# A change to a kernel

A Trainium2 kernel in raw Bass. Each change is traced through the code before it is run; then its result is given, and at the end why.

## The inputs

From the reference program:

~~~python
kernel_name = 'mk_perceiver_d1_seqx_r2_40a6de'
~~~

The reference program's inputs, by name, type and shape:

~~~text
x: float32 [4, 128, 512]
ctx_1024: float32 [4, 2048, 512]
L0_xattn_Wq: float32 [512, 512]
L0_xattn_bq: float32 [512]
L0_xattn_Wk: float32 [512, 512]
L0_xattn_bk: float32 [512]
L0_xattn_Wv: float32 [512, 512]
L0_xattn_bv: float32 [512]
L0_xattn_Wo: float32 [512, 512]
L0_xattn_bo: float32 [512]
L0_attn_Wq: float32 [512, 512]
L0_attn_Wk: float32 [512, 512]
L0_attn_Wv: float32 [512, 512]
L0_attn_Eq: float32 [129, 32]
L0_attn_Ek: float32 [129, 32]
L0_attn_Ev: float32 [129, 32]
L0_ffn_Wq: float32 [512, 512]
L0_ffn_bq: float32 [512]
L0_ffn_Wk: float32 [512, 512]
L0_ffn_bk: float32 [512]
L0_ffn_Wv: float32 [512, 512]
L0_ffn_bv: float32 [512]
L0_ffn_Wp: float32 [512, 512]
L0_ffn_bp: float32 [512]
L0_ffn_Wr: float32 [15, 512]
L0_ffn_br: float32 [15]
L0_ffn_Ws: float32 [2, 512]
L0_ffn_bs: float32 [2]
L0_ffn_temperature: float32 [16, 1, 1]
L0_ffn_query_embedding: float32 [16, 1, 32]
~~~

## The kernel

This version passes the check below. Parts that the changes do not touch are left out, as marked.

~~~python
from contextlib import ExitStack
import concourse.bass as bass
import numpy as np
from concourse import mybir
F32 = mybir.dt.float32
F32R = mybir.dt.float32r
ACT = mybir.ActivationFunctionType
ALU = mybir.AluOpType
AX = mybir.AxisListType
P = 128
B = 4
D = 512
C = D // P
H = 16
HD = D // H
J = P // HD
# ... lines 17 to 22 left out
LB = 16
LG = P // LB
WIN = P + LB - 1
ROWS = J * WIN
RUN = ROWS - LB + 1
PITCH = ROWS + LB + 4
GROUP = B * LB * PITCH - LB
SIDE = B * LB
# ... lines 31 to 33 left out
SCALE = float(HD) ** -0.5
def program(nc, a, out):
    with ExitStack() as ctx:
# ... lines 37 to 47 left out
        blocks = sb("blocks", [P, G, J, P])
# ... lines 49 to 66 left out
        ev_rel = extra[:, :].rearrange("p (l d) -> p l d", d=HD)
# ... lines 68 to 71 left out
        tab = sb("tab", [P, 3, 2 * P])
# ... lines 73 to 82 left out
        w_gate = sb("w_gate", [P, C, HD])
# ... lines 84 to 88 left out
        ps = ctx.enter_context(nc.psum_tensor("ps", [P, 8, 512], F32))
# ... lines 90 to 129 left out
        y_ln0, y_ln = v_buf[:, 1], v_buf[:, 0]
        def ln_bank(k, b):
            return (b, LN_BANKS[b], (4, 5, 6, 0)[b])[k]
        def ln_source(k, b):
            return (x_res[:, b, :], ps[:, OUT_BANKS[b], :], ps[:, b, :])[k]
        wq_raw, wk_raw, wv_raw = (half(0, 16 * n, 16 * n + 16) for n in range(3))
        pos_w = tab[:, 2, :]
        k_lb = v_buf[:, 0].rearrange("p b n -> p (b n)").rearrange("p (h l b) -> p h l b", h=C, b=B)
        q_lb = k_t[:, :, :].rearrange("p h (l b) -> p h l b", b=B)
        def q_rows(hg):
            spare, at = (extra, B * ROWS) if hg < 2 else (flat, 6 * B * ROWS)
# ... lines 141 to 146 stand in the diff
        ring = blocks[:, :].rearrange("p g j q -> p (g j q)")
        flat = s_buf[:, :, :, :].rearrange("p n h q -> p (n h q)")
        def staged(n):
            base = (n + 2) % SLOTS * SLOT
            return ring[:, base:base + 2 * ROWS].rearrange("p (g j w) -> p g j w", g=2, j=J)
        def slot_landed(engine, *slots):
            for slot in slots:
                n = (slot - 2) % SLOTS
                engine.wait_ge(s[f"rel_out_{n}"], 32 * len(range(n, NROUND, SLOTS)))
        def rows_of(t):
            return t.rearrange("p (b r) -> p b r", b=B)
        def rk_part(u):
            return rows_of(flat[:, u * B * ROWS:(u + 1) * B * ROWS])
        def rq_part(u):
            slot = u % 3
            if slot == 2:
                return rows_of(extra[:, 0:B * ROWS])
            return rows_of(flat[:, (C + slot) * B * ROWS:(C + slot + 1) * B * ROWS])
        def heads(t):
            return t.rearrange("p b (j w) -> p b j w", j=J)[:, :, :, 0:P]
        lg_all = flat[:, 0:G * ROWS].rearrange("p (u b j w) -> p u b j w", u=C, b=B, j=J)[:, :, :, :, 0:P]
        def lg(u):
            return flat[:, u * B * ROWS:(u + 1) * B * ROWS].rearrange("p (n w) -> p n w", w=WIN)[:, :, 0:P]
        ev_rows = v_buf[:, 1]
        def per_head(t, b):
            return t[:, :].rearrange("p (c b j o) -> p b c j o", c=C, b=B, o=1)[:, b].broadcast_to([P, C, J, HD])
        def by_head(t):
            return t.rearrange("p (c j d) -> p c j d", c=C, j=J)
# ... lines 175 to 183 left out
        names = """x_in_0 x_in_1 x_in_2 x_in_3 wq_in wk_in wv_in cols_in bv_in bo_in tab_in ctx_in_0 ctx_in_1 ctx_hi ctx_lo wq_split xq_split wkv_hi wkv_lo wraw_in wodd_in wsplit_hi wsplit_lo wo_lo wq2_lo
# ... lines 185 to 189 left out
            zero_done wkb_ev_in kf_evac kr_evac qr_evac q2_psum q2_evac k2_psum v2_psum v2_evac rel_psum rq_evac rk_evac
# ... lines 191 to 201 left out
        WEIGHTS = [("Wo1", "kv_psum", k_step(T - 1, C - 1) + 1), ("Wk2", "kv_psum", 8 * T), ("Wq2", "wo_psum", B), ("Wv2", "k2_psum", C),
                   ("Wq3", "q2_psum", C), ("Wk3", "v2_psum", B), ("Wv3", "q3_psum", B), ("Wp3", "k3_psum", C)]
        @block.sync
        def _(sp):
            def load(dst, src, name):
                sp.dma_start(dst, src).then_inc(s[name], 16)
            first, rest = slice(0, C // 2), slice(C // 2, C)
# ... lines 209 to 216 left out
            load(tab[:, :, 0:2 * P - 1], a["RelTab"], "tab_in")
# ... lines 218 to 220 left out
            def ctx_load(t):
                if t >= 2:
                    sp.wait_ge(s["ctx_hi"], C * (t - 1))
                    sp.wait_ge(s["ctx_lo"], C * (t - 1))
# ... lines 225 to 229 left out
            load(b_gate[:], a["bg"].partition_broadcast(P), "small_in")
            for t in range(2, T):
                ctx_load(t)
            def weight_load(n):
                if n < 2:
                    sp.wait_ge(s["ctx_hi"], C * (T - 1 + n))
                    sp.wait_ge(s["ctx_lo"], C * (T - 1 + n))
                else:
                    sp.wait_ge(s["wo_lo" if n == 2 else "wsplit_lo"], C if n == 2 else n - 1)
                if n == 3:
                    sp.wait_ge(s["wq2_lo"], 1)
# ... lines 241 to 247 stand in the diff
                    src = staged(n)[side * SIDE:(side + 1) * SIDE]
                    load(dst, src.rearrange("p g j w -> p g (j w)"), f"rel_out_{n % SLOTS}")
            def rel_load(kind, u):
                for n in (4 * u + 2 * kind, 4 * u + 2 * kind + 1):
                    sp.wait_ge(s[f"rel_out_{n % SLOTS}"], 32 * (n // SLOTS + 1))
                first = (u + kind * C) * LG * GROUP + LB - 1
                rows = bass.AP(scratch.tensor, first, [[B * PITCH - 1, P], [PITCH, B], [1, RUN]])
                dst = rk_part(u) if kind else rq_part(u)
                load(dst[:, :, 0:RUN], rows, f"rk_in_{u}" if kind else f"rq_in_{u}")
            for n in range(4):
                weight_load(n)
            for n in range(4):
                rel_store(n)
            for u in range(C):
                if u == 3:
                    sp.wait_ge(s["lg_psum"], 1)
# ... lines 264 to 272 left out
            sp.wait_ge(s["lg_psum"], 3)
            load(ev_rel, a["EvRel"], "wkb_ev_in")
            weight_load(5)
            sp.wait_ge(s["ev2"], 4)
            load(bias3, a["bias3"].rearrange("(o n) e -> o n e", o=1).broadcast_to([P, 3, D]), "ctxb_b3_in")
            weight_load(6)
            weight_load(7)
            for b in range(B):
                sp.wait_ge(s["fin_done"], b + 1)
                sp.dma_start(out[b], x_res[:, b, :]).then_inc(s["out_done"], 16)
            sp.wait_ge(s["out_done"], 16 * B)
        @block.tensor
        def _(pe):
            mm = nc.tensor.matmul
            PARTS = ((0, 0), (0, 1), (1, 0))
            x_parts, w_parts = (x_hi, x_lo), (w_hi, w_lo)
            def transposes(y, k, b):
                pe.wait_ge(s["ln_done"], B * k + b + 1)
                for c in range(C):
                    last = nc.tensor.transpose(ps[:, ln_bank(k, b), c * P:(c + 1) * P], y[:, b, c * P:(c + 1) * P], ident[:])
                last.then_inc(s["tr_done"], 1)
            def proj_t(slot, bank, done, hg, low_ready=None, x_parts=x_parts):
                for n, (u, v) in enumerate(PARTS):
                    if n == 2 and low_ready is not None:
                        pe.wait_ge(s[low_ready[0]], low_ready[1])
                    for c in range(C):
# ... lines 299 to 310 stand in the diff
                    if n == 2 and low_ready is not None:
                        pe.wait_ge(s[low_ready[0]], low_ready[1])
                    for c in range(C):
                        last = mm(ps[:, bank, :], x_parts[u][:, c, b * P:(b + 1) * P], w_parts[v][:, slot, c, :],
                                  start=n + c == 0, stop=n == 2 and c == C - 1)
                last.then_inc(done, 1)
            def residual_in(b):
                if b == 0:
                    pe.wait_ge(s["xb_done"], 1)
                    pe.wait_ge(s["kv_evac"], 8 * T)
                elif b == 1:
                    pe.wait_ge(s["attn_dve"], T + 2)
                mm(ps[:, OUT_BANKS[b], :], ident[:], x_res[:, b, :], start=True, stop=False, skip_group_check=True)
            def out_term(b, c, u, v, last):
                return mm(ps[:, OUT_BANKS[b], :], ctx_parts[1][u][:, c, b * P:(b + 1) * P], w_parts[v][:, 0, c, :],
                          start=False, stop=last, skip_group_check=True)
# ... lines 327 to 343 left out
            def out_proj(slot, bank, done, b, x_parts=x_parts, low_ready=None):
                for n, (u, v) in enumerate(PARTS):
                    if n == 2 and low_ready is not None:
                        pe.wait_ge(s[low_ready], b + 1)
                    for c in range(C):
                        last = mm(ps[:, bank, :], x_parts[u][:, b, c * P:(c + 1) * P], w_parts[v][:, slot, c, :],
                                  start=n + c == 0, stop=n == 2 and c == C - 1)
                last.then_inc(done, 1)
            def weight_ready(n):
                pe.wait_ge(s["wsplit_lo"], n)
            def project_k(t, i, products=slice(0, 3 * C)):
# ... lines 355 to 363 left out
                for n in range(3 * C)[products]:
# ... lines 365 to 367 left out
                    last = mm(ps[:, k_bank(t, i), :], w_parts[v][:, 0, n % C, i * P:(i + 1) * P],
                              ctx_parts[t % 2][u][:, n % C, :], start=n == 0, stop=n == 3 * C - 1, skip_group_check=True)
                if products.stop == 3 * C:
                    last.then_inc(s["kv_psum"], 1)
            def project_v(t, b, products=slice(0, 3 * C)):
# ... lines 373 to 378 left out
                elif (t, b) == (T - 1, 3):
                    pe.wait_ge(s["kv_evac"], v_step(t, 1) + 1)
                elif v_bank(t, b) == 4:
                    pe.wait_ge(s["kv_evac"], v_step(t, b))
                elif v_bank(t, b) == 6:
# ... lines 384 to 386 left out
                for n in range(3 * C)[products]:
                    u, v = PARTS[n // C]
                    last = mm(ps[:, v_bank(t, b), :], ctx_parts[t % 2][u][:, n % C, b * P:(b + 1) * P],
                              w_parts[v][:, 1, n % C, :], start=n == 0, stop=n == 3 * C - 1, skip_group_check=True)
                if products.stop == 3 * C:
                    last.then_inc(s["kv_psum"], 1)
            def score(t, w):
# ... lines 394 to 403 left out
                for b in range(B):
                    for j in range(J):
                        rows, keys = slice(j * HD, (j + 1) * HD), slice(b * P, (b + 1) * P)
                        pair = ps[:, j, :].rearrange("p (i q v) -> p i q v", i=2, v=2)[:, b // 2, :, b % 2]
                        last = mm(pair, k_t[rows, w, keys], q_t[rows, w, keys], start=True, stop=True, skip_group_check=True)
                last.then_inc(s["s_psum"], 1)
            def attend(t, w):
# ... lines 411 to 416 left out
                elif w < 3:
# ... lines 418 to 423 left out
                bank = av_bank(t, w)
                probs = piece(t, 2 * w, 2).rearrange("p e (u i q v) -> p (e u) i q v", u=2, i=2, v=2)
                for b in range(B):
                    for j in range(J):
                        h = w * J + j
                        last = mm(ps[j * HD:(j + 1) * HD, bank, b * P:(b + 1) * P], v_of(t)[:, b, h * HD:(h + 1) * HD],
                                  probs[:, j, b // 2, :, b % 2], start=b == 0 and (opens or t == 0),
                                  stop=opens or t == T - 1, skip_group_check=True)
# ... lines 432 to 434 left out
            def head_sums(n):
                for p in range(n):
                    pe.wait_ge(s["exp_done"], 8 * (T - 1) + p + 1)
                    for u in range(2):
                        last = mm(ps[:, 1, :], ident[:], piece(T - 1, p)[:, 0, u * D:(u + 1) * D], start=p + u == 0,
                                  stop=p == n - 1 and u == 1, skip_group_check=True)
                last.then_inc(s["s_psum"], 1)
            def keep_warm(bank, n):
                for _ in range(n):
                    mm(ps[:, bank, 0:P], ident[:], ident[:], start=True, stop=True, skip_group_check=True)
            def first_keys(k, n):
# ... lines 446 to 449 left out
                elif v:
# ... lines 451 to 453 left out
                for hg in range(C):
                    for c in (2 * k, 2 * k + 1):
                        last = mm(ps[:, k_bank(0, hg), :], w_parts[v][:, 0, c, hg * P:(hg + 1) * P], x_parts[u][:, c, :],
                                  start=(k, n, c) == (0, 0, 0), stop=(k, n, c) == (1, 2, C - 1), skip_group_check=True)
                    if (k, n) == (1, 2):
                        last.then_inc(s["kv_psum"], 1)
            def query(hg, n):
# ... lines 461 to 469 left out
                elif v:
# ... lines 471 to 473 left out
                for c in range(C):
                    last = mm(ps[:, q_bank(hg), :], (wq_hi, wq_lo)[v][:, c, hg * P:(hg + 1) * P], (xq_hi, xq_lo)[u][:, c, :],
                              start=n == 0 and c == 0, stop=n == 2 and c == C - 1, skip_group_check=True)
# ... lines 477 to 493 left out
            mm(ps[:, 0, 0:2 * P - 1], r_all[0:HD, :], pos_w[0:HD, 0:2 * P - 1], start=True,
# ... lines 495 to 497 left out
            def gather(w):
# ... lines 499 to 501 left out
                mm(ps[:, av_bank(T - 2, w), :], ident[:], acc[:, w // 2, :], start=True, stop=False, skip_group_check=True)
# ... lines 503 to 507 left out
            project_v(0, 0, slice(0, AHEAD))
            score(0, C - 1)
            project_v(0, 0, slice(AHEAD, 3 * C))
# ... lines 511 to 514 left out
            for t in range(2, T):
                last_tile = t == T - 1
                project_k(t, 0, slice(0 if t == 2 else AHEAD, 3 * C))
# ... lines 518 to 523 left out
                project_k(t, 2, slice(0, AHEAD))
                score(t, 1)
                project_k(t, 2, slice(AHEAD, 3 * C))
# ... lines 527 to 535 left out
                else:
                    project_k(t + 1, 0, slice(0, AHEAD))
# ... lines 538 to 556 left out
            for w in range(1, C):
                attend(T - 1, w)
            out_rest(0)
            residual_in(1)
            for b in range(1, B):
                out_rest(b)
            for b in range(B):
                transposes(y_ln, 1, b)
                if b == B - 2:
                    pe.wait_ge(s["x1_done"], 2)
                    keep_warm(OUT_BANKS[1], 4)
# ... lines 568 to 602 stand in the diff
                            r = 4 * part + 2 * g + side
# ... lines 604 to 617 stand in the diff
            def logits(u):
                pe.wait_ge(s[f"rq_in_{u}"], 16)
                if u == 0:
                    pe.wait_ge(s["kr_evac"], C)
                else:
                    pe.wait_ge(s["lg_done"], u)
                for j in (0, 2, 3, 1):
                    if u == 0 and j == 1:
                        pe.wait_ge(s["qr_evac"], C)
                    for b in range(B):
                        mm(ps[:, 4 + j, b * P:(b + 1) * P], heads(rq_part(u))[:, b, j, :], ident[:],
                           start=b == 0, stop=False, is_transpose=True, skip_group_check=True)
                for b in range(B):
                    for j in range(J):
                        rows = slice(j * HD, (j + 1) * HD)
                        last = mm(ps[:, 4 + j, b * P:(b + 1) * P], q_rows(u)[rows, b * P:(b + 1) * P],
                                  k_rows(u)[rows, b * P:(b + 1) * P], start=False, stop=True, skip_group_check=True)
                last.then_inc(s["lg_psum"], 1)
            def attention_t(u, batches=range(B)):
# ... lines 637 to 641 left out
                elif u == 2:
                    pe.wait_ge(s["v2_evac"], 3)
                elif u == C - 1:
                    pe.wait_ge(s["lg_done"], C + 1)
                for b in batches:
                    if u in (1, 2):
                        pe.wait_ge(s["at_done"], B * (u - 1) + b + 1)
                        if (u, b) == (1, 1):
                            pe.wait_ge(s["v2_evac"], 2)
                    if u == C - 1:
                        pe.wait_ge(s["exp2"], C + b)
                    for j in range(J):
                        last = nc.tensor.transpose(ps[:, base + b, j * P:(j + 1) * P], lg_all[:, u, b, j, :], ident[:])
# ... lines 655 to 667 stand in the diff
            logits(0)
            for n in range(14, 16):
                relative(n)
            logits(1)
            values2(0, 0)
            attention_t(0)
            logits(2)
            values2(1, 1)
            attention_t(1)
            values2(2, 0)
            logits(3)
            attention_t(2)
            values2(3, 1)
            def attend2(hg):
                for b in range(B):
                    if hg == C - 1:
                        pe.wait_ge(s["at_done"], 3 * B + b + 1)
                    for j in range(J):
                        part = slice((hg * J + j) * HD, (hg * J + j + 1) * HD)
                        last = mm(ps[j * HD:(j + 1) * HD, b, hg * P:(hg + 1) * P], v_buf[:, 1, b, part],
                                  probs_t(hg)[:, b, j, :], start=hg == 0, stop=hg == C - 1, skip_group_check=True)
# ... lines 689 to 698 left out
            def attended_t(b):
                pe.wait_ge(s["av2_evac"], b + 1)
                for hg in range(C):
                    last = mm(ps[:, b, hg * P:(hg + 1) * P], k_t[:, b, hg * P:(hg + 1) * P], ident[:],
                              start=hg == 0, stop=False, is_transpose=True, skip_group_check=True)
                last.then_inc(s["av2_t"], 1)
            pe.wait_ge(s["wkb_ev_in"], 32)
            for bank in range(4):
                if bank == 1:
                    for b in range(B):
                        attended_t(b)
                for n in range(8):
                    for i in range(4):
                        l = i * HD + bank * 8 + n
                        last = mm(ps[i * HD:(i + 1) * HD, 4 + bank, n * 64:(n + 1) * 64], ev_rel[:, l, :],
                                  blocks[:, :, :, l].rearrange("p (u b) j -> p b u j", u=C), start=n == 0, stop=n == 7,
                                  skip_group_check=True)
                last.then_inc(s["ev2"], 1)
            def queries3(b):
                if b == 0:
                    weight_ready(4)
                for n, (u, v) in enumerate(PARTS):
# ... lines 721 to 728 left out
                    for c in range(C):
                        last = mm(ps[:, THIRD_BANKS[b], :], x_parts[u][:, c, b * P:(b + 1) * P], w_parts[v][:, 0, c, :],
                                  start=n + c == 0, stop=n == 2 and c == C - 1, skip_group_check=True)
                last.then_inc(s["q3_psum"], 1)
            def table_values(b):
                pe.wait_ge(s["av2_done"], b + 1)
                pe.wait_ge(s["ev_mul"], b + 1)
                mm(ps[:, b, :], ident[:], ev_rows[:, b, :], start=False, stop=True,
                   skip_group_check=True).then_inc(s["x2_psum"], 1)
            def add_zeros(n):
                for _ in range(n):
                    mm(ps[:, B - 1, 0:P], m_all[:], ident[:], start=False, stop=False, skip_group_check=True)
# ... lines 741 to 769 left out
            def logits3(u):
# ... lines 771 to 776 left out
                for b in range(B):
                    for j in range(J):
                        rows = slice(j * HD, (j + 1) * HD)
                        cols_b = slice(b * P, (b + 1) * P)
                        last = mm(ps[:, j, cols_b], q3_t[rows, u, cols_b], k_t[rows, u, cols_b], start=True, stop=True,
                                  skip_group_check=True)
                last.then_inc(s["lg3_psum"], 1)
            def attention3_t(u, batches=range(B)):
                pe.wait_ge(s["exp3"], u + 1)
                for b in batches:
# ... lines 787 to 790 left out
                    for j in range(J):
                        last = nc.tensor.transpose(ps[:, THIRD_BANKS[b], j * P:(j + 1) * P], lg3(u)[:, b * J + j, :], ident[:])
                    last.then_inc(s["at3_psum"], 1)
            def values3_sum(u):
# ... lines 795 to 798 left out
                for b in range(B):
                    for j in range(J):
                        h = u * J + j
                        last = mm(ps[j * HD:(j + 1) * HD, b, u * P:(u + 1) * P], v_buf[:, 1, b, h * HD:(h + 1) * HD],
                                  probs_t(u)[:, b, j, :], start=u == 0, stop=u == C - 1, skip_group_check=True)
                    if u == C - 1:
                        last.then_inc(s["av3"], 1)
            def gates():
                pe.wait_ge(s["ot3_done"], B)
                for hg in range(C):
                    for b in range(B):
                        last = mm(ps[b * HD:(b + 1) * HD, THIRD_BANKS[0], 0:P], w_gate[:, hg, :],
                                  k_t[:, b, hg * P:(hg + 1) * P], start=hg == 0, stop=hg == C - 1, skip_group_check=True)
# ... lines 812 to 856 left out
        def _(act):
            copy = nc.scalar.copy
# ... lines 859 to 861 left out
            def weight_hi(n):
# ... lines 863 to 867 left out
                copy(w_hi[:, n % 2], weight_raw(n)).then_inc(s["wsplit_hi"], 1)
            def ctx_split(t, b):
# ... lines 870 to 873 left out
                rows = slice(b * P, (b + 1) * P)
                copy(ctx_parts[t % 2][0][:, :, rows], raw_of(t)[:, :, rows]).then_inc(s["ctx_hi"], 1)
# ... lines 876 to 881 left out
            def v_copy(t, b):
# ... lines 883 to 885 left out
                elif t >= 2:
                    act.wait_ge(s["av_done"], C * (t - 1))
                copy(v_of(t)[:, b, :], ps[:, v_bank(t, b), :]).then_inc(s["kv_evac"], 1)
            def s_copy(t, w):
# ... lines 890 to 892 left out
                for u in range(2):
                    copy(piece(t, 2 * w + u).rearrange("p e (u n) -> p (e u) n", u=2),
                         ps[:, 2 * u:2 * u + 2, :]).then_inc(s["s_evac"], 1)
            def late_copy(t, w):
# ... lines 897 to 899 left out
                copy((late if t > 0 else acc)[:, w // 2, :], ps[:, av_bank(t, w), :]).then_inc(s["late_evac"], 1)
# ... lines 901 to 909 left out
            def first_weight_hi(k, name):
                part = slice(2 * k, 2 * k + 2)
                act.wait_ge(s[name], 16)
                copy(w_hi[:, 0, part], wk_raw[:, part]).then_inc(s["wkv_hi"], 1)
            def first_ctx_hi(k, name):
                act.wait_ge(s[name], 16)
                for c in (2 * k, 2 * k + 1):
                    copy(x_hi[:, c, :], raw[:, c, :]).then_inc(s["ctx_hi"], 1)
            def query_hi(b):
                act.wait_ge(s["tr_done"], b + 1)
                copy(xq_hi[:, :, b * P:(b + 1) * P],
# ... lines 921 to 936 left out
            copy(wq_hi[:, 0:2], wq_raw[:, 0:2]).then_inc(s["wq_split"], 1)
# ... lines 938 to 1001 left out
            def split_hi(k, b):
# ... lines 1003 to 1005 left out
                copy(x_hi[:, :, b * P:(b + 1) * P],
# ... lines 1007 to 1012 left out
            for c in range(C):
                act.wait_ge(s["av_done"], C * (T - 1) + c + 1)
                copy(odd_hi[:, c, :], ps[:, av_bank(T - 1, c), :]).then_inc(s["x_hi_done"], 1)
            def residual1(b):
                act.wait_ge(s["ln_done"], B + b + 1)
                copy(x_res[:, b, :], ps[:, OUT_BANKS[b], :]).then_inc(s["x1_done"], 1)
            for b in range(B - 1):
                ln_std(1, b)
                residual1(b)
            ln_std(1, B - 1)
            for b in range(B):
                split_hi(1, b)
# ... lines 1025 to 1039 stand in the diff
            def exp2(u):
                if u < C - 1:
                    act.wait_ge(s["sub2"], u + 1)
                    nc.scalar.activation(lg(u), lg(u), ACT.Exp, scale=SCALE).then_inc(s["exp2"], 1)
                    return
                for b in range(B):
                    if b % 2 == 0:
                        act.wait_ge(s["sub2"], C + b // 2)
                    for n in range(b * J, b * J + J):
                        last = nc.scalar.activation(lg(u)[:, n, :], lg(u)[:, n, :], ACT.Exp, scale=SCALE,
                                                    bias=rmax[:, u * H + n:u * H + n + 1])
                    last.then_inc(s["exp2"], 1)
            def at_copy(u):
                base = 0 if u < C - 1 else 4
                slot_landed(act, *((0, 1), (2, 3), (4,), (5,))[u])
                for b in range(B):
                    act.wait_ge(s["at_psum"], B * u + b + 1)
                    copy(probs_t(u)[:, b], ps[:, base + b, :].rearrange("p (j l) -> p j l", j=J)).then_inc(s["at_done"], 1)
            keys2(0)
# ... lines 1059 to 1066 stand in the diff
            relative(15)
            exp2(0)
            values2(0, 0)
            at_copy(0)
            exp2(1)
            values2(1, 1)
            at_copy(1)
            values2(2, 0)
            exp2(2)
            at_copy(2)
            exp2(3)
            at_copy(3)
            weight_hi(4)
            for b in range(B):
                act.wait_ge(s["av2"], b + 1)
                copy(k_t[:, b, :], ps[:, b, :]).then_inc(s["av2_evac"], 1)
            weight_hi(5)
            def residual2(b):
                act.wait_ge(s["ln_done"], 2 * B + b + 1)
                copy(x_res[:, b, :], ps[:, b, :]).then_inc(s["x2_done"], 1)
# ... lines 1087 to 1112 left out
            def at3_copy(u):
                for b in range(B):
                    act.wait_ge(s["at3_psum"], B * u + b + 1)
                    copy(probs_t(u)[:, b], ps[:, THIRD_BANKS[b], :].rearrange("p (j q) -> p j q", j=J)).then_inc(s["at3_done"], 1)
# ... lines 1117 to 1137 left out
            for b in range(B):
                act.wait_ge(s["av3"], b + 1)
                copy(k_t[:, b, :], ps[:, b, :]).then_inc(s["ot3_evac"], 1)
            for b in range(B):
                act.wait_ge(s["ot3_done"], b + 1)
                copy(x_hi[:, b, :], k_t[:, b, :]).then_inc(s["ot3_hi"], 1)
# ... lines 1144 to 1146 left out
        def _(pool):
# ... lines 1148 to 1157 left out
            def v_bias(t, b):
                pool.wait_ge(s["kv_evac"], v_step(t, b) + 1)
                v = v_of(t)[:, b, :]
                pool.tensor_tensor(v, v, bv_all, ALU.add).then_inc(s["v_ready"], 1)
            def ctx_split(t, b):
                pool.wait_ge(s["ctx_hi"], B * t + b + 1)
                rows = slice(b * P, (b + 1) * P)
                hi, lo = ctx_parts[t % 2]
                pool.tensor_tensor(lo[:, :, rows], raw_of(t)[:, :, rows], hi[:, :, rows],
# ... lines 1167 to 1170 left out
            def out_weight_lo(c):
                pool.wait_ge(s["wsplit_hi"], 1)
                done = pool.tensor_tensor(w_lo[:, 0, c], raw[:, c], w_hi[:, 0, c], ALU.subtract)
                done.then_inc(s["wo_lo"], 1)
            def spread(t, n):
                return t[:, :].rearrange("p (o q u) -> p o q u", o=1, u=1).broadcast_to([P, n, P, 2])
            def pairs(t, p, n):
                return piece(t, p, n).rearrange("p e (u q v) -> p (e u) q v", q=P, v=2)
            def subtract(t):
                pool.wait_ge(s["m_done"], 2 * t + 1)
                part = pairs(t, 6, 2)
                pool.tensor_tensor(part, part, spread(m_all, 8), ALU.subtract).then_inc(s["sub_pool"], 1)
            def normalise(t, first=8 - POOL_PIECES, end=8):
                pool.wait_ge(s["r_done"], 2 * t + 1)
                for p in range(first, end):
                    part = pairs(t, p, 1)
                    pool.tensor_tensor(part, part, spread(r_all, 4), ALU.mult).then_inc(s["attn_pool"], 1)
            def late_add(t, w):
# ... lines 1189 to 1192 left out
                pool.tensor_tensor(acc[:, n, :], acc[:, n, :], late[:, n, :], ALU.add).then_inc(s["acc_done"], 1)
# ... lines 1194 to 1197 left out
            bo = bo_all.rearrange("p (o e) -> p o e", o=1).broadcast_to([P, B, D])
            pool.tensor_tensor(x_res[:], x_res[:], bo, ALU.add).then_inc(s["xb_done"], 1)
            for t in range(T):
                if 1 <= t < T - 1:
                    normalise(t - 1)
                elif t == T - 1:
# ... lines 1204 to 1243 left out
            bp = bias3[:, 2:3, :].broadcast_to([P, B, D])
            pool.tensor_tensor(x_res[:], x_res[:], bp, ALU.add).then_inc(s["xp_done"], 1)
# ... lines 1246 to 1249 left out
        def _(dve):
# ... lines 1251 to 1262 left out
            def split_lo(k, b):
                dve.wait_ge(s["x_hi_done"], B * (k + 1) + b + 1)
                cols_b = slice(b * P, (b + 1) * P)
# ... lines 1266 to 1271 left out
            def first_weight_lo(k):
                part = slice(2 * k, 2 * k + 2)
                dve.wait_ge(s["wkv_hi"], k + 1)
                tt(w_lo[:, 0, part], wk_raw[:, part], w_hi[:, 0, part], ALU.subtract).then_inc(s["wkv_lo"], 1)
# ... lines 1276 to 1291 left out
            for b in range(B):
                dve.wait_ge(s["x_hi_done"], b + 1)
                cols_b = slice(b * P, (b + 1) * P)
# ... lines 1295 to 1300 left out
            tt(pos_w[0:HD, 0:2 * P - 1], tab[0:HD, 1, 0:2 * P - 1], tab[0:HD, 2, 0:2 * P - 1],
# ... lines 1302 to 1305 left out
            nc.vector.tensor_copy(pos_w[0:SIDE, 0:2 * P - 1], ps[0:SIDE, 0, 0:2 * P - 1]).then_inc(s["pos_done"], 1)
            nc.vector.tensor_copy(pos_w[SIDE:P, LB:2 * P - 1], ps[SIDE:P, 0, 0:2 * P - 1 - LB]).then_inc(s["pos_done"], 1)
# ... lines 1308 to 1316 left out
            def pairs(t, p, n):
# ... lines 1318 to 1338 left out
            def subtract(t):
                dve.wait_ge(s["m_done"], 2 * t + 2)
                for u in range(3):
                    part = pairs(t, 2 * u, 2)
                    tt(part, part, m_wide.broadcast_to([P, 8, P, 2]), ALU.subtract).then_inc(s["sub_dve"], 1)
            def total(t, k):
# ... lines 1345 to 1348 left out
                nc.vector.tensor_reduce(r_ps if k == 0 else z_next[:, k % 2, :], over_pairs(t, p, n), AX.XY,
                                        ALU.add).then_inc(s["sum_done"], 1)
            def inverse(t):
                dve.wait_ge(s["sum_done"], 3 * t + 2)
                tt(r_ps, r_ps, z_next[:, 1, :], ALU.add).then_inc(s["z_steps"], 1)
# ... lines 1354 to 1356 left out
                tt(r_ps, r_ps, z_next[:, 0, :], ALU.add).then_inc(s["z_steps"], 1)
# ... lines 1358 to 1363 left out
            def inverse_last():
                t = T - 1
                dve.wait_ge(s["sum_done"], 3 * t + 2)
                tt(r_ps, r_ps, z_next[:, 1, :], ALU.add).then_inc(s["z_steps"], 1)
                total(t, 2)
                dve.wait_ge(s["s_psum"], C * T + 1)
                nc.vector.tensor_reduce(m_next[:, 0, :], ps[:, 1, :].rearrange("p (u q v) -> p q u v", u=2, v=2), AX.XY,
                                        ALU.add).then_inc(s["sum_done"], 1)
                dve.wait_ge(s["sum_done"], 3 * t + 3)
                dve.wait_ge(s["z_steps"], 2 * t + 1)
                tt(r_ps, r_ps, z_next[:, 0, :], ALU.add).then_inc(s["z_steps"], 1)
                dve.wait_ge(s["sum_done"], 3 * t + 4)
                dve.wait_ge(s["z_steps"], 2 * t + 2)
                tt(r_ps, r_ps, m_next[:, 0, :], ALU.add).then_inc(s["z_steps"], 1)
# ... lines 1378 to 1382 left out
            def normalise(t):
                dve.wait_ge(s["r_done"], 2 * t + 2)
                for p, n in ((0, 2),) if t < T - 1 else ((0, 2), (2, 2), (4, 2)):
                    part = pairs(t, p, n)
                    tt(part, part, r_wide.broadcast_to([P, 4 * n, P, 2]), ALU.mult).then_inc(s["attn_dve"], 1)
# ... lines 1388 to 1416 left out
                dve.wait_ge(s["wo_psum"], b + 1)
                moments(1, b)
            for b in range(B):
                moments1(b)
                normalised(1, b)
            for b in range(B):
                split_lo(1, b)
            dve.wait_ge(s["wsplit_hi"], 3)
            tt(w_lo[:, 0, 2:4], raw[:, 2:4], w_hi[:, 0, 2:4], ALU.subtract).then_inc(s["wq2_lo"], 1)
            dve.wait_ge(s["soft_act"], 2)
            nc.vector.scalar_tensor_tensor(soft[:, 0], temp[:], 0.0, soft[:, 2], ALU.max, ALU.add).then_inc(s["soft_dve"], 1)
            dve.wait_ge(s["soft_dve"], 2)
            tt(cols[:, 3, :], cols[:, 3, :], soft[:, 0, H:H + C], ALU.mult).then_inc(s["qe_done"], 1)
            def relative(n):
# ... lines 1431 to 1441 stand in the diff
                dve.wait_ge(s["lg_psum"], u + 1)
                dve.wait_ge(s[f"rk_in_{u}"], 16)
                part = heads(rk_part(u))
                tt(part, ps[:, 4:8, :].rearrange("p j (b m) -> p b j m", b=B), part, ALU.add).then_inc(s["lg_done"], 1)
            def softmax2(u):
                dve.wait_ge(s["lg_done"], u + 1)
                nc.vector.tensor_reduce(rmax[:, u * H:(u + 1) * H], lg(u), AX.X, ALU.max).then_inc(s["max2"], 1)
                dve.wait_ge(s["max2"], u + 1)
                tt(lg(u), lg(u), keys(rmax, u), ALU.subtract).then_inc(s["sub2"], 1)
            def softmax2_last(n):
                u = C - 1
                part = heads(rk_part(u))[:, 2 * n:2 * n + 2]
                tt(part, ps[:, 4:8, :].rearrange("p j (b m) -> p b j m", b=B)[:, 2 * n:2 * n + 2], part,
                   ALU.add).then_inc(s["lg_done"], 1)
                dve.wait_ge(s["lg_done"], C + n)
                top = rmax[:, u * H + 8 * n:u * H + 8 * n + 8]
                nc.vector.tensor_reduce(top, lg(u)[:, 8 * n:8 * n + 8], AX.X, ALU.max).then_inc(s["max2"], 1)
                dve.wait_ge(s["max2"], C + n)
                nc.vector.tensor_scalar(top, top, -SCALE, None, ALU.mult).then_inc(s["sub2"], 1)
            def total2(u):
# ... lines 1462 to 1478 stand in the diff
                add2(u)
                softmax2(u)
            total2(0)
            dve.wait_ge(s["lg_psum"], C)
            dve.wait_ge(s["rk_in_3"], 16)
            softmax2_last(0)
            softmax2_last(1)
            dve.wait_ge(s["v2_psum"], B)
            nc.vector.tensor_copy(v_buf[:, 1, B - 1, :], ps[:, 1, :]).then_inc(s["v2_dve"], 1)
            for u in range(1, C):
                total2(u)
# ... lines 1490 to 1493 left out
            for b in range(B):
# ... lines 1495 to 1497 left out
                tt(ps[:, b, :], ps[:, b, :], x_res[:, b, :], ALU.add).then_inc(s["av2_done"], 1)
            def ev_transpose(b):
                if b == 0:
                    dve.wait_ge(s["ev2"], 4)
                cols_ev = ps[:, 4:8, :].rearrange("p a n -> p (a n)").rearrange("p (l n) -> p n l", l=HD)
                nc.vector.transpose(ev_rows[:, b, :].rearrange("p (n d) -> p n d", d=HD),
# ... lines 1504 to 1520 left out
            def bias_q3(b):
                dve.wait_ge(s["q3_psum"], b + 1)
                tt(q3[:, b, :], ps[:, THIRD_BANKS[b], :], bias3[:, 0, :], ALU.add).then_inc(s["q3_bias"], 1)
            def squares3(b):
                dve.wait_ge(s["q3_sq"], b + 1)
                nc.vector.tensor_reduce(rsum[:, b * H:(b + 1) * H], sq3[:, b, :].rearrange("p (h d) -> p h d", d=HD), AX.X,
                                        ALU.add).then_inc(s["q3_ss"], 1)
            def bias_v3(b):
                dve.wait_ge(s["v3_psum"], b + 1)
                tt(v_buf[:, 1, b, :], ps[:, THIRD_BANKS[b], :], bias3[:, 1, :], ALU.add).then_inc(s["v3_done"], 1)
            def softmax3(u):
                dve.wait_ge(s["lg3_psum"], u + 1)
                part = ps[:, 0:J, :].rearrange("p j (b m) -> p b j m", b=B)
                top = rmax[:, u * H:(u + 1) * H]
                nc.vector.tensor_reduce(top.rearrange("p (b j) -> p b j", b=B), part, AX.X, ALU.max).then_inc(s["max3"], 1)
                dve.wait_ge(s["max3"], u + 1)
                wide = top.rearrange("p (b j o) -> p b j o", b=B, o=1).broadcast_to([P, B, J, P])
                tt(lg3(u).rearrange("p (b j) m -> p b j m", b=B), part, wide, ALU.subtract).then_inc(s["sub3"], 1)
            def total3(u):
                dve.wait_ge(s["exp3"], u + 1)
                nc.vector.tensor_reduce(rsum[:, u * H:(u + 1) * H], lg3(u), AX.X, ALU.add).then_inc(s["sum3"], 1)
# ... lines 1542 to 1560 left out
            tt(r3.rearrange("p (b h) -> p b h", b=B), rinv[:, :].rearrange("p (b h) -> p b h", b=B),
               soft[:, 0:1, 0:H].broadcast_to([P, B, H]), ALU.mult).then_inc(s["q3_rsp"], 1)
            dve.wait_ge(s["q3_rsp"], 2)
            for b in range(B):
                dst = q3[:, b, :].rearrange("p (h d) -> p h d", d=HD)
                tt(dst, dst, r3[:, b * H:(b + 1) * H].rearrange("p (h o) -> p h o", o=1).broadcast_to([P, H, HD]),
                   ALU.mult).then_inc(s["q3_done"], 1)
            dve.wait_ge(s["qe_done"], 1)
            for hg in (2, 3):
                dve.wait_ge(s["q3t_psum"], hg + 1)
                nc.vector.tensor_scalar(q3_t[:, hg, :], ps[:, hg, :], cols[:, 3, hg:hg + 1], None,
                                        ALU.add).then_inc(s["q3t_dve"], 1)
# ... lines 1573 to 1599 left out
            tt(gate[:], ps[:, THIRD_BANKS[1], 0:P].rearrange("p (b g) -> p b g", b=B)[:, :, 0:NG],
               b_gate[:, :].rearrange("p (o g) -> p o g", o=1).broadcast_to([P, B, NG]), ALU.add).then_inc(s["g_bias"], 1)
# ... lines 1602 to 1606 left out
            tt(routed, routed, gtmp[:, :, 0:1].broadcast_to([P, B, NR]), ALU.subtract).then_inc(s["g_sub"], 1)
            tt(shared, shared, gtmp[:, :, 1:2].broadcast_to([P, B, 2]), ALU.subtract).then_inc(s["g_sub"], 1)
# ... lines 1609 to 1611 left out
            nc.vector.tensor_reduce(gtmp[:, :, 2], routed, AX.X, ALU.add).then_inc(s["g_steps"], 1)
            nc.vector.tensor_reduce(gtmp[:, :, 3], shared, AX.X, ALU.add).then_inc(s["g_steps"], 1)
            dve.wait_ge(s["g_top"], B)
            nc.vector.tensor_reduce(gtmp[:, :, 4], top8[:, :, 0:3], AX.X, ALU.add).then_inc(s["g_steps"], 1)
# ... lines 1616 to 1618 left out
            tt(shared, shared, gtmp[:, :, 3:4].broadcast_to([P, B, 2]), ALU.mult).then_inc(s["g_steps"], 1)
# ... lines 1620 to 1622 left out
            tt(gtmp[:, :, 5], gate[:, :, NR], gate[:, :, NR + 1], ALU.add).then_inc(s["g_steps"], 1)
# ... lines 1624 to 1629 left out
            tt(rstd[:], gtmp[:, :, 6], gtmp[:, :, 7], ALU.add).then_inc(s["g_steps"], 1)
            dve.wait_ge(s["g_steps"], 10)
            dve.wait_ge(s["xp_done"], 1)
            for b in range(B):
                dve.wait_ge(s["y_psum"], b + 1)
                nc.vector.scalar_tensor_tensor(x_res[:, b, :], ps[:, b, :], rstd[:, b:b + 1], x_res[:, b, :],
                                               ALU.mult, ALU.add).then_inc(s["fin_done"], 1)
def kernel(**inputs):
# ... lines 1638 to 1644 left out
    arrays = {
# ... lines 1646 to 1653 left out
        "RelTab": np.tile(np.stack([f["L0_attn_Ek"][np.clip(127 - span, -64, 64) + 64].T,
                                    f["L0_attn_Eq"][np.clip(span - 127, -64, 64) + 64].T,
                                    f["L0_attn_Ek"][np.clip(span - 127, -64, 64) + 64].T], axis=1), (J, 1, 1)),
        "Wq3": chunks(f["L0_ffn_Wq"].T), "Wk3": chunks(f["L0_ffn_Wk"].T), "Wv3": chunks(f["L0_ffn_Wv"].T),
        "Wp3": chunks(f["L0_ffn_Wp"].T),
        "Wg": chunks(np.concatenate([f["L0_ffn_Wr"], f["L0_ffn_Ws"], np.zeros((HD - NG, D), np.float32)]).T),
        "bg": np.concatenate([f["L0_ffn_br"], f["L0_ffn_bs"]]),
        "temp": f["L0_ffn_temperature"].reshape(H),
        "temp_rows": np.repeat(f["L0_ffn_temperature"].reshape(C, J), HD, axis=1).T,
# ... lines 1663 to 1666 left out
    aps = {k: nc.dram_tensor("in_" + k, v.shape, mybir.dt.from_np(v.dtype), kind="ExternalInput").ap()
           for k, v in arrays.items()}
    out = nc.dram_tensor("out", (B, P, D), F32, kind="ExternalOutput").ap()
# ... lines 1670 to 1672 left out
~~~

## The check

Each version is built for the chip and then run in the instruction-level simulator with its race detector on. The run must end, and the outputs must be finite and agree with the reference within bounds. A version can fail by a data race, a semaphore race, a deadlock, NaN or inf, wrong values, a read of memory that it has not written, or a refusal by the build. The simulator fills memory that was never written with NaN and refuses most reads of bytes that still belong to an earlier tile.

## Change 1, to the kernel above

~~~diff
--- before.py
+++ after.py
@@ -141,6 +141,8 @@
             return spare[:, at + hg % 2 * D:at + hg % 2 * D + D]
         def k_rows(hg):
             return v_buf[:, 1, hg, :]
+        def rel_bank(n, pair):
+            return ((0, 2), (6, 0), (2, 6))[n][pair] if n < 3 else 2 * pair
         def by_row(t):
             return t.rearrange("p l b -> p b l")
         scratch = nc.dram_tensor("rel_scratch", (2, C, LG * GROUP), F32, kind="Internal").ap()
@@ -241,7 +243,7 @@
                 load(weight_raw(n), a[WEIGHTS[n][0]], "wodd_in" if n == 1 else "wraw_in")
             def rel_store(n):
                 kind = n // 2 % 2
-                sp.wait_ge(s["rk_evac" if kind else "rq_evac"], n // 4 * 2 + n % 2 + 1)
+                sp.wait_ge(s["rk_evac" if kind else "rq_evac"], 2 * (n // 4 * 2 + n % 2 + 1))
                 first = (n // 4 + kind * C) * LG * GROUP + 4 * (n % 2) * GROUP
                 for side in range(2):
                     dst = bass.AP(scratch.tensor, first + side * GROUP, [[PITCH, SIDE], [2 * GROUP, 2], [1, ROWS]])
@@ -299,12 +301,12 @@
                         last = mm(ps[:, bank, :], w_parts[v][:, slot, c, hg * P:(hg + 1) * P], x_parts[u][:, c, :],
                                   start=n + c == 0, stop=n == 2 and c == C - 1)
                 last.then_inc(done, 1)
-            def proj_half(slot, bank, done, hg, k):
+            def proj_part(slot, bank, done, hg, k, of):
                 terms = [(u, v, c) for u, v in PARTS for c in range(C)]
-                for u, v, c in terms[6 * k:6 * k + 6]:
+                for u, v, c in terms[len(terms) * k // of:len(terms) * (k + 1) // of]:
                     last = mm(ps[:, bank, :], w_parts[v][:, slot, c, hg * P:(hg + 1) * P], x_parts[u][:, c, :],
                               start=(u, v, c) == terms[0], stop=(u, v, c) == terms[-1], skip_group_check=True)
-                if k == 1:
+                if k == of - 1:
                     last.then_inc(done, 1)
             def proj_n(slot, bank, done, b, x_parts=x_parts, low_ready=None):
                 for n, (u, v) in enumerate(PARTS):
@@ -568,35 +570,41 @@
             keep_warm(OUT_BANKS[1], 3)
             weight_ready(1)
             pe.wait_ge(s["x_hi_done"], 3 * C)
-            def keys2(hg, k):
+            def keys2(hg, k, of=2):
                 if hg == 0 and k == 0:
                     pe.wait_ge(s["x1_done"], 1)
                 if hg == 0 and k == 1:
                     pe.wait_ge(s["x_lo_done"], 2 * C)
                 if k == 0 and hg > 0:
-                    pe.wait_ge(s["kf_evac"], hg)
+                    pe.wait_ge(s["kf_evac"], 2 * hg)
                     pe.wait_ge(s["kr_evac"], hg)
-                proj_half(1, 4, s["k2_psum"], hg, k)
-            def queries2(hg, k):
+                proj_part(1, 4, s["k2_psum"], hg, k, of)
+            def queries2(hg, k, of=2):
                 if k == 0 and hg > 0:
-                    pe.wait_ge(s["q2_evac"], hg)
+                    pe.wait_ge(s["q2_evac"], 2 * hg)
                     pe.wait_ge(s["qr_evac"], hg)
                 if k == 0 and hg == 0:
                     weight_ready(2)
                     pe.wait_ge(s["wq2_lo"], 1)
                     pe.wait_ge(s["x1_done"], 2)
-                proj_half(0, 5, s["q2_psum"], hg, k)
+                proj_part(0, 5, s["q2_psum"], hg, k, of)
             def relative(n):
                 hg, kind, part = n // 4, n // 2 % 2, n % 2
                 rows_lb, table = (q_lb, 0) if kind else (k_lb, 1)
                 if n == 0:
                     pe.wait_ge(s["x1_done"], B)
+                elif n == 1:
+                    pe.wait_ge(s["rq_evac"], 1)
+                elif n == 2:
+                    pe.wait_ge(s["rq_evac"], 3)
+                elif n == 3:
+                    pe.wait_ge(s["rq_evac"], 4)
+                    pe.wait_ge(s["rk_evac"], 1)
                 elif n % 4 in (1, 2):
-                    pe.wait_ge(s["rq_evac"], 2 * hg + n % 4)
+                    pe.wait_ge(s["rq_evac"], 2 * (2 * hg + n % 4))
                 else:
-                    pe.wait_ge(s["rk_evac"], 2 * ((n - 1) // 4) + (1 if n % 4 == 3 else 2))
-                if part == 0:
-                    pe.wait_ge(s["q2_evac" if kind else "kf_evac"], hg + 1)
+                    pe.wait_ge(s["rk_evac"], 2 * (2 * ((n - 1) // 4) + (1 if n % 4 == 3 else 2)))
+                pe.wait_ge(s["q2_evac" if kind else "kf_evac"], 2 * hg + part + 1)
                 for g in range(2):
                     for side in range(2):
                         for j in range(J):
@@ -604,14 +612,14 @@
                             rows = slice(j * HD, (j + 1) * HD)
                             group = rows_lb[rows, hg, r * LB:(r + 1) * LB, :].rearrange("p l b -> p (l b)")
                             window = P - LB * (r + 1)
-                            last = mm(ps[side * SIDE:(side + 1) * SIDE, j, g * WIN:(g + 1) * WIN], group,
-                                      tab[rows, table, window:window + WIN], start=True, stop=True, skip_group_check=True)
+                            last = mm(ps[side * SIDE:(side + 1) * SIDE, rel_bank(n, j // 2) + j % 2, g * WIN:(g + 1) * WIN],
+                                      group, tab[rows, table, window:window + WIN], start=True, stop=True, skip_group_check=True)
                 last.then_inc(s["rel_psum"], 1)
             def values2(b, bank):
                 if b == 0:
                     weight_ready(3)
                 if b == 0:
-                    pe.wait_ge(s["rk_evac"], 2 * C)
+                    pe.wait_ge(s["rk_evac"], 4 * C)
                 else:
                     pe.wait_ge(s["at_done"], (2, B + 1, 2 * B + 2)[b - 1])
                 proj_n(1, bank, s["v2_psum"], b)
@@ -655,13 +663,22 @@
                     last.then_inc(s["at_psum"], 1)
             for k in range(2):
                 keys2(0, k)
+            queries2(0, 0, 4)
             for k in range(2):
-                queries2(0, k)
                 relative(k)
+                queries2(0, k + 1, 4)
+            queries2(0, 3, 4)
             for hg in range(1, C):
-                for k in range(2):
-                    keys2(hg, k)
-                    relative(4 * hg - 2 + k)
+                if hg == 1:
+                    relative(2)
+                    keys2(1, 0, 4)
+                    relative(3)
+                    for k in range(1, 4):
+                        keys2(1, k, 4)
+                else:
+                    for k in range(2):
+                        keys2(hg, k)
+                        relative(4 * hg - 2 + k)
                 for k in range(2):
                     queries2(hg, k)
                     relative(4 * hg + k)
@@ -1025,15 +1042,25 @@
             residual1(B - 1)
             def keys2(hg):
                 act.wait_ge(s["k2_psum"], hg + 1)
-                copy(by_row(k_lb[:, hg]), ps[:, 4, :].rearrange("p (b l) -> p b l", b=B)).then_inc(s["kf_evac"], 1)
+                for rows in (slice(0, SIDE), slice(SIDE, P)):
+                    copy(by_row(k_lb[:, hg, rows]),
+                         ps[:, 4, :].rearrange("p (b l) -> p b l", b=B)[:, :, rows]).then_inc(s["kf_evac"], 1)
             def queries2(hg):
                 act.wait_ge(s["q2_psum"], hg + 1)
-                copy(by_row(q_lb[:, hg]), ps[:, 5, :].rearrange("p (b l) -> p b l", b=B)).then_inc(s["q2_evac"], 1)
+                for rows in (slice(0, SIDE), slice(SIDE, P)):
+                    copy(by_row(q_lb[:, hg, rows]),
+                         ps[:, 5, :].rearrange("p (b l) -> p b l", b=B)[:, :, rows]).then_inc(s["q2_evac"], 1)
             def relative(n):
                 act.wait_ge(s["rel_psum"], n + 1)
                 if n >= SLOTS:
                     act.wait_ge(s[f"rel_out_{n % SLOTS}"], 32 * (n // SLOTS))
-                copy(staged(n), ps[:, 0:J, 0:2 * WIN].rearrange("p j (g w) -> p g j w", g=2)).then_inc(s["rk_evac"], 1)
+                if n >= 4:
+                    copy(staged(n), ps[:, 0:J, 0:2 * WIN].rearrange("p j (g w) -> p g j w", g=2)).then_inc(s["rk_evac"], 2)
+                    return
+                for pair in range(2):
+                    bank = rel_bank(n, pair)
+                    copy(staged(n)[:, :, 2 * pair:2 * pair + 2],
+                         ps[:, bank:bank + 2, 0:2 * WIN].rearrange("p j (g w) -> p g j w", g=2)).then_inc(s["rk_evac"], 1)
             def values2(b, bank):
                 act.wait_ge(s["v2_psum"], b + 1)
                 copy(v_buf[:, 1, b, :], ps[:, bank, :]).then_inc(s["v2_evac"], 1)
@@ -1059,8 +1086,11 @@
             queries2(0)
             for hg in range(1, C):
                 relative(4 * hg - 2)
-                keys2(hg)
+                if hg > 1:
+                    keys2(hg)
                 relative(4 * hg - 1)
+                if hg == 1:
+                    keys2(hg)
                 queries2(hg)
             weight_hi(3)
             relative(14)
@@ -1431,11 +1461,14 @@
                 dve.wait_ge(s["rel_psum"], n + 1)
                 if n >= SLOTS:
                     dve.wait_ge(s[f"rel_out_{n % SLOTS}"], 32 * (n // SLOTS))
-                for g in range(2):
-                    window = P - LB * (n % 2 * 4 + 2 * g + 1)
-                    p_w = pos_w[:, window:window + WIN].rearrange("p (o w) -> p o w", o=1).broadcast_to([P, J, WIN])
-                    done = tt(staged(n)[:, g], ps[:, 0:J, g * WIN:(g + 1) * WIN], p_w, ALU.add)
-                done.then_inc(s["rq_evac"], 1)
+                pairs = [(pair, 2) for pair in (0, 2)] if n < 4 else [(0, J)]
+                for j, width in pairs:
+                    bank = rel_bank(n, j // 2)
+                    for g in range(2):
+                        window = P - LB * (n % 2 * 4 + 2 * g + 1)
+                        p_w = pos_w[:, window:window + WIN].rearrange("p (o w) -> p o w", o=1).broadcast_to([P, width, WIN])
+                        done = tt(staged(n)[:, g, j:j + width], ps[:, bank:bank + width, g * WIN:(g + 1) * WIN], p_w, ALU.add)
+                    done.then_inc(s["rq_evac"], width // 2)
             def keys(t, b):
                 return t[:, b * H:(b + 1) * H].rearrange("p (h o) -> p h o", o=1).broadcast_to([P, H, P])
             def add2(u):
@@ -1462,17 +1495,20 @@
                 dve.wait_ge(s["exp2"], u + 1 if u < C - 1 else C - 1 + B)
                 nc.vector.tensor_reduce(rsum[:, u * H:(u + 1) * H], lg(u), AX.X, ALU.add).then_inc(s["sum2"], 1)
             def query_rows(hg):
-                dve.wait_ge(s["q2_evac"], hg + 1)
+                dve.wait_ge(s["q2_evac"], 2 * hg + 2)
                 nc.vector.tensor_copy(q_rows(hg), ps[:, 5, :]).then_inc(s["qr_evac"], 1)
             def key_rows(hg):
-                dve.wait_ge(s["kf_evac"], hg + 1)
+                dve.wait_ge(s["kf_evac"], 2 * hg + 2)
                 nc.vector.tensor_copy(k_rows(hg), ps[:, 4, :]).then_inc(s["kr_evac"], 1)
             for hg in range(C):
-                key_rows(hg)
+                if hg > 0:
+                    key_rows(hg)
                 relative(4 * hg)
                 if hg == C - 1:
                     query_rows(hg)
                 relative(4 * hg + 1)
+                if hg == 0:
+                    key_rows(hg)
                 if hg < C - 1:
                     query_rows(hg)
             for u in range(C - 1):
~~~

### Trace

1. Hunks in order.
- `rel_bank(n, pair)`: PSUM bank of a head pair, (0,2), (6,0), (2,6) for n = 0, 1, 2, then (0,2).
- `rel_store`: thresholds on `rq_evac`/`rk_evac` doubled.
- `proj_half` becomes `proj_part(..., of)`: 12 terms in `of` pieces, banks 4 and 5.
- PE `keys2`, `queries2`, `relative`, `values2`: thresholds on `kf_evac`, `q2_evac`, `rq_evac`, `rk_evac`; relative outputs go to `rel_bank`.
- PE order: hg 0 and hg 1 rearranged in quarters.
- ACT `keys2`/`queries2`: two copies over l halves, one increment each. ACT `relative`: two pair copies for n < 4, otherwise an increment of 2.
- ACT order: `keys2(1)` after `relative(3)`.
- DVE `relative`: pair loop for n < 4. `query_rows`/`key_rows`: thresholds doubled; `key_rows(0)` moved after `relative(1)`.

2. Can a store leave before its slot is whole? `rel_store` waits `2 * (n // 4 * 2 + n % 2 + 1)`. DVE: n=0 gives `rq_evac` 1, 2; n=1 gives 3, 4; n=4 adds `width // 2` = 2, total 6. Stores wait 2, 4, 6. ACT: n=2 gives `rk_evac` 1, 2; n=3 gives 3, 4; n=6 gives 6; n=15 gives 16. Stores wait 2, 4, 6, 16. Each semaphore has one incrementing engine in the printed code, so no other increment can meet a wait. The counts agree.

3. `proj_part`: 12 terms. With of=2 the slices are 0:6 and 6:12; with of=4 they are 0:3, 3:6, 6:9, 9:12. `start` falls on terms[0] only, `stop` on terms[-1], and the increment at `k == of - 1`. Between pieces the PE writes relative banks, never 4 or 5: the largest set is {0,1,2,3,6,7}. The zero region of a start is one bank, as the Trainium skill's PSUM page states, so the open groups in 4 and 5 keep their bits.

4. Halved evacuation: does `relative(0)` read only l rows already written? It waits `kf_evac` ≥ 2*0+0+1 = 1. Its r = 2*g + side is 0..3, so l is 0..63. ACT's first slice is `slice(0, SIDE)` with SIDE = 4*16 = 64. Part 1 has r 4..7, l 64..127, and waits 2. In `k_lb[:, hg, rows]` the layout is (l b), so the halves are contiguous disjoint blocks of 256 elements: ACT's second copy and the PE's part 0 read do not overlap. Destination and source shapes are both [P, 4, 64]. For hg=1, part 0 waits `kf_evac` 3 and queries wait `q2_evac` 3 at n=6. These are the first halves of the second head group.

5. Bank reuse, by hand.
- n=0 writes banks 0,1 and 2,3. It waits `x1_done` B.
- n=1 writes 6,7 and 0,1. Bank 0,1 was read by DVE's first pair, `rq_evac` 1; the wait is 1. DVE may still read 2,3, which n=1 does not write.
- n=2 writes 2,3 and 6,7. The readers are n=0's second pair (2) and n=1's first (3); the wait is 3. DVE may still read 0,1.
- n=3 writes 0,1 and 2,3. The readers are n=1's second pair (`rq_evac` 4) and n=2's first (`rk_evac` 1); both waits are present. ACT may still read 6,7.
- n=4: `rk_evac` ≥ 2*(0+2) = 4. n=5: `rq_evac` ≥ 6. n=6: 8. n=7: `rk_evac` ≥ 2*(2+1) = 6. n=15: 2*(2*3+1) = 14, which is n=14's total.
No wait is short.

6. Row tiles: the PSUM page warns that different row tiles writing one bank together collide. Within one n the four j land in four distinct banks. Across n, bank 0 passes from j=0 (n=0) to j=2 (n=1), but `rq_evac` 1 follows `rel_psum` 1, hence the completion of n=0's last matmul. Matmuls complete in order, so n=0's earlier ones are done too. The same holds for 2,3 at n=2 and 6,7 at n=2.

7. Banks 6 and 7 are new for relatives. Who used them last? `OUT_BANKS` and `LN_BANKS` values are left out. Residual copies from `OUT_BANKS` are covered by `x1_done` B, waited at n=0. ACT's `split_hi(1, b)` reads are covered by `x_hi_done` 3*C, and DVE's `split_lo` by `x_lo_done` 2*C in `keys2(0, 1)`, both ahead of `relative(1)` in PE order. Afterwards `logits(0)` writes 6,7, behind n=4's wait `rk_evac` ≥ 4. That closes both ends.

8. Banks 4 and 5 between ACT and DVE. `key_rows` waits `2 * hg + 2`, both ACT halves, so ACT and DVE do not read bank 4 together. PE `keys2(1,0)` waits `kf_evac` 2 and `kr_evac` 1. For queries: `q2_evac` 2 and `qr_evac` 1. Through hg=3 the same formulas give 6 and 3. DVE reading bank 4 in `key_rows(0)` beside ACT reading bank 5 is two different banks.

9. Does the new order close a cycle?
PE: K0, Q0 first quarter, R0, Q0 second, R1, Q0 third and fourth, R2, K1 first, R3, K1 rest, Q1 half, R4, Q1 half, R5, K2 half, R6, K2 half, R7.
ACT: keys2(0), queries2(0), R2, R3, keys2(1), queries2(1), R6, keys2(2), R7, queries2(2).
DVE: R0, R1, key_rows(0), query_rows(0), key_rows(1), R4, R5, query_rows(1).
R2 needs `q2_evac` 1: ACT queries2(0), whose `q2_psum` 1 is issued by the PE before R2. K1's first quarter needs `kr_evac` 1: DVE after R1, with `kf_evac` 2 already given. R3 needs `rk_evac` 1 from ACT R2. ACT keys2(1) needs `k2_psum` 2, which needs only PE work up to K1's end, and R3 is issued before it. R4 needs `kf_evac` 3 and `rk_evac` 4, both ACT work ahead of queries2(1). Q1 needs `qr_evac` 1, which DVE gives from `q2_evac` 2. R6 needs `q2_evac` 3 and `rq_evac` 8, given after Q1 and R5. ACT keys2(2) needs `k2_psum` 3, before R7 in PE order. Every arrow points backward. hg=3 keeps the loop form, with query_rows(3) between R12 and R13: R13 needs only `rq_evac` and `kf_evac` 8, while `q2_psum` 4 comes from Q3's second half.
At that point the PE runs queries2(3,0), R12, queries2(3,1), R13. query_rows(3) waits `q2_evac` 8, behind queries2(3,1) and ACT R10, keys2(3), R11, queries2(3). R13 waits `rq_evac` 14 from DVE R12, earlier. No cycle.

10. Early Q0: `queries2(0, 0, 4)` waits `weight_ready(2)`, `wq2_lo` and `x1_done` 2, and comes after keys2(0,1)'s `x_lo_done`. Both x parts are present. Bank 5 is covered as before.

11. Operand shapes. DVE: `staged(n)[:, g, j:j + width]` is [P, 2, 143], PSUM `bank:bank + width` with a 143 slice matches, and `p_w` broadcasts to width. There is one PSUM input. ACT: both sides [P, 2, 2, 143]. The local list `pairs` shadows the function only inside `relative`. For n ≥ 4, `rel_bank(n, 0)` is 0 and width is 4.

12. Increment of 2 on a compute instruction: `then_inc(s["rk_evac"], 2)` and `width // 2`. The Trainium skill's overview says compute semaphores increment by 1. Whether the builder refuses 2 is not shown by the printed lines; `then_inc` takes a value, but printed compute increments are all 1. This stays a residual risk.

13. `values2(0, 0)` waits `rk_evac` 4*C = 16, the final total, before overwriting bank 0. Left-out lines could hold other waits on the doubled semaphores; none is printed.

14. Weighing: no race, cycle or shape fault was found. The riskiest new access is `relative(2)` writing banks 2, 3, 6, 7 while DVE may read 0, 1; `pe.wait_ge(s["rq_evac"], 3)` closes it. The increment of 2 is the main doubt. The version is expected to pass.

Verdict before the run: it passes the check (chance of passing: 82 in 100).

### Result

The version passed the check.

## Why change 1 passed

A near version failed with a data race:

~~~text
PsumBankConflict: PSUM bank conflict (core 0): DVE READ(ps) and the earlier PE WRITE(ps) both use PSUM bank 0, partitions 0-31, and nothing orders them: the earlier instruction is PE instruction #3774 and engine DVE is only synchronized with PE instructions through #3773.
Prior Instruction I-4618 :  PE Matmult wait:S[kf_evac]>=1 out=[dt.float32@ps_set+143:[[4096, 64], [1, 143]]] in=[dt.float32@tab_set+336:[[768, 32], [1, 143]], dt.float32@v_buf_set+128:[[4096, 32], [1, 64]]] start_tensor_calc=True stop_tensor_calc=True tile_size=(32, 64) tile_position=(0, 0) 
[cut]
~~~

From that version to this one (the hunks that bear on the fault; 2 others are left out):

~~~diff
--- before.py
+++ after.py
@@ -142,4 +142,6 @@
         def k_rows(hg):
             return v_buf[:, 1, hg, :]
+        def rel_bank(n, pair):
+            return ((0, 2), (6, 0), (2, 6))[n][pair] if n < 3 else 2 * pair
         def by_row(t):
             return t.rearrange("p l b -> p b l")
@@ -587,25 +589,31 @@
                     pe.wait_ge(s["x1_done"], 2)
                 proj_part(0, 5, s["q2_psum"], hg, k, of)
-            def relative_half(n, g):
+            def relative(n):
                 hg, kind, part = n // 4, n // 2 % 2, n % 2
                 rows_lb, table = (q_lb, 0) if kind else (k_lb, 1)
                 if n == 0:
                     pe.wait_ge(s["x1_done"], B)
+                elif n == 1:
+                    pe.wait_ge(s["rq_evac"], 1)
+                elif n == 2:
+                    pe.wait_ge(s["rq_evac"], 3)
+                elif n == 3:
+                    pe.wait_ge(s["rq_evac"], 4)
+                    pe.wait_ge(s["rk_evac"], 1)
+                elif n % 4 in (1, 2):
+                    pe.wait_ge(s["rq_evac"], 2 * (2 * hg + n % 4))
                 else:
-                    before = (n - 1) // 4 * 2 + (n - 1) % 2
-                    pe.wait_ge(s["rk_evac" if (n - 1) // 2 % 2 else "rq_evac"], 2 * before + g + 1)
+                    pe.wait_ge(s["rk_evac"], 2 * (2 * ((n - 1) // 4) + (1 if n % 4 == 3 else 2)))
                 pe.wait_ge(s["q2_evac" if kind else "kf_evac"], 2 * hg + part + 1)
-                for side in range(2):
-                    for j in range(J):
-                        r = 4 * part + 2 * g + side
-                        rows = slice(j * HD, (j + 1) * HD)
-                        group = rows_lb[rows, hg, r * LB:(r + 1) * LB, :].rearrange("p l b -> p (l b)")
-                        window = P - LB * (r + 1)
-                        last = mm(ps[side * SIDE:(side + 1) * SIDE, j, g * WIN:(g + 1) * WIN], group,
-                                  tab[rows, table, window:window + WIN], start=True, stop=True, skip_group_check=True)
+                for g in range(2):
+                    for side in range(2):
+                        for j in range(J):
+                            r = 4 * part + 2 * g + side
+                            rows = slice(j * HD, (j + 1) * HD)
+                            group = rows_lb[rows, hg, r * LB:(r + 1) * LB, :].rearrange("p l b -> p (l b)")
+                            window = P - LB * (r + 1)
+                            last = mm(ps[side * SIDE:(side + 1) * SIDE, rel_bank(n, j // 2) + j % 2, g * WIN:(g + 1) * WIN],
+                                      group, tab[rows, table, window:window + WIN], start=True, stop=True, skip_group_check=True)
                 last.then_inc(s["rel_psum"], 1)
-            def relative(n):
-                for g in range(2):
-                    relative_half(n, g)
             def values2(b, bank):
                 if b == 0:
@@ -1045,9 +1052,14 @@
                          ps[:, 5, :].rearrange("p (b l) -> p b l", b=B)[:, :, rows]).then_inc(s["q2_evac"], 1)
             def relative(n):
+                act.wait_ge(s["rel_psum"], n + 1)
                 if n >= SLOTS:
                     act.wait_ge(s[f"rel_out_{n % SLOTS}"], 32 * (n // SLOTS))
-                for g in range(2):
-                    act.wait_ge(s["rel_psum"], 2 * n + g + 1)
-                    copy(staged(n)[:, g], ps[:, 0:J, g * WIN:(g + 1) * WIN]).then_inc(s["rk_evac"], 1)
+                if n >= 4:
+                    copy(staged(n), ps[:, 0:J, 0:2 * WIN].rearrange("p j (g w) -> p g j w", g=2)).then_inc(s["rk_evac"], 2)
+                    return
+                for pair in range(2):
+                    bank = rel_bank(n, pair)
+                    copy(staged(n)[:, :, 2 * pair:2 * pair + 2],
+                         ps[:, bank:bank + 2, 0:2 * WIN].rearrange("p j (g w) -> p g j w", g=2)).then_inc(s["rk_evac"], 1)
             def values2(b, bank):
                 act.wait_ge(s["v2_psum"], b + 1)
@@ -1447,11 +1459,15 @@
             tt(cols[:, 3, :], cols[:, 3, :], soft[:, 0, H:H + C], ALU.mult).then_inc(s["qe_done"], 1)
             def relative(n):
+                dve.wait_ge(s["rel_psum"], n + 1)
                 if n >= SLOTS:
                     dve.wait_ge(s[f"rel_out_{n % SLOTS}"], 32 * (n // SLOTS))
-                for g in range(2):
-                    dve.wait_ge(s["rel_psum"], 2 * n + g + 1)
-                    window = P - LB * (n % 2 * 4 + 2 * g + 1)
-                    p_w = pos_w[:, window:window + WIN].rearrange("p (o w) -> p o w", o=1).broadcast_to([P, J, WIN])
-                    tt(staged(n)[:, g], ps[:, 0:J, g * WIN:(g + 1) * WIN], p_w, ALU.add).then_inc(s["rq_evac"], 1)
+                pairs = [(pair, 2) for pair in (0, 2)] if n < 4 else [(0, J)]
+                for j, width in pairs:
+                    bank = rel_bank(n, j // 2)
+                    for g in range(2):
+                        window = P - LB * (n % 2 * 4 + 2 * g + 1)
+                        p_w = pos_w[:, window:window + WIN].rearrange("p (o w) -> p o w", o=1).broadcast_to([P, width, WIN])
+                        done = tt(staged(n)[:, g, j:j + width], ps[:, bank:bank + width, g * WIN:(g + 1) * WIN], p_w, ALU.add)
+                    done.then_inc(s["rq_evac"], width // 2)
             def keys(t, b):
                 return t[:, b * H:(b + 1) * H].rearrange("p (h o) -> p h o", o=1).broadcast_to([P, H, P])
~~~

The change lets the PE start a relative product while an earlier one is still being read out. The most fragile place is therefore a PE write into a bank that DVE or ACT is still reading.

Two things keep it right. In `relative`, `last.then_inc(s["rel_psum"], 1)` comes after both `g` passes, and the readers wait `dve.wait_ge(s["rel_psum"], n + 1)`. Then `rel_bank`, with waits such as `pe.wait_ge(s["rq_evac"], 1)` for n=1, sends the next product only to pairs already read out or, as 6,7 at n=1, not yet used by a relative product.

The near version counted halves: DVE waited `2 * n + g + 1`, which is 1 for n=0, g=0. The PE went straight on to g=1 in the same bank `j`. The named write fits. `ps_set+143` is WIN = 128 + 16 - 1, so g=1; `tile_position=(0, 0)` is j=0; `kf_evac` >= 1 is n=0. DVE was synchronized through #3773, likely the last g=0 matmul, and the write is #3774. The message does not print the DVE instruction; it is likely the g=0 add over columns 0 to 142.

The deciding rule, from the message and the PSUM page, is that bank and quadrant count, so disjoint columns still collide.

The trace in hindsight. The forecast was right.

Steps 5 and 6 decided it. Recounted, n=1, 2 and 3 wait `rq_evac` 1, 3 and 4, n=3 also `rk_evac` 1, and each covers the pairs of earlier relative products that this product overwrites; banks 6,7 at n=1 hold none, and step 7 covers them. Step 6 states that `rq_evac` 1 follows `rel_psum` 1 and so n=0's last matmul, which is the ordering the near version lost. The trace did not single out the one increment per product as the guard.

The result settles step 12 for builder and simulator: an increment of 2 on a compute instruction is accepted. Its behaviour on a chip is not run. Step 7 partly rested on left-out `OUT_BANKS` and `LN_BANKS`, and step 13 on unseen waits; the simulator found no conflict there.

To carry over. When a PSUM evacuation is split to overlap with matmuls, check that each reader's wait covers every matmul into its banks up to the reuse wait, by bank and quadrant; splitting by columns inside one bank separates nothing.
